# A change to a kernel

A Trainium2 kernel in raw Bass. Each change is traced through the code before it is run; then its result is given, and at the end why.

## The inputs

The reference program's inputs, by name, type and shape:

~~~text
L0_attn_x: float32 [4, 1024, 128]
L0_attn_W_qkv_v: float32 [32, 128]
L0_attn_W_qkv_u: float32 [384, 32]
L0_attn_W_o_v: float32 [32, 128]
L0_attn_W_o_u: float32 [128, 32]
L0_ffn_gate_w1: float32 [128, 128]
L0_ffn_gate_b1: float32 [128]
L0_ffn_gate_w2: float32 [8, 128]
L0_ffn_gate_b2: float32 [8]
L0_ffn_W1: float32 [512, 128]
L0_ffn_b1: float32 [512]
L0_ffn_W2: float32 [128, 512]
L0_ffn_b2: float32 [128]
L0_ffn_TW1: float32 [8, 512, 128]
L0_ffn_Tb1: float32 [8, 512]
L0_ffn_TW2: float32 [8, 128, 512]
L0_ffn_Tb2: float32 [8, 128]
L1_attn_Wq: float32 [128, 128]
L1_attn_Wk: float32 [128, 128]
L1_attn_Wv: float32 [128, 128]
L1_ffn_Wqkv: float32 [6, 128, 3072]
L1_ffn_q_scale: float32 [6, 64]
L1_ffn_k_scale: float32 [6, 64]
L1_ffn_Wo: float32 [6, 1024, 128]
L1_ffn_ln_g: float32 [6, 128]
L1_ffn_ln_b: float32 [6, 128]
L1_ffn_W1: float32 [6, 128, 682]
L1_ffn_b1: float32 [6, 682]
L1_ffn_W2: float32 [6, 341, 128]
L1_ffn_b2: float32 [6, 128]
~~~

## The kernel

This version passes the check below. Parts that the changes do not touch are left out, as marked.

~~~python
from contextlib import ExitStack
import concourse.bass as bass
import numpy as np
from concourse import mybir
F32 = mybir.dt.float32
BF16 = mybir.dt.bfloat16
ALU = mybir.AluOpType
ACT = mybir.ActivationFunctionType
AX_X = mybir.AxisListType.X
P = 128
BATCH, SEQ, DIM = 4, 1024, 128
TOKENS = BATCH * SEQ
# ... lines 13 to 16 left out
HEADS = 16
HD = DIM // HEADS
RANK = 32
FF, EXPERTS = 512, 8
DEPTH, DH, WIN = 6, 64, 32
INNER = HEADS * DH
# ... lines 23 to 32 left out
GROUPS = BATCH * HEADS // GH
SM_SCALE = 1.0 / float(np.sqrt(np.float32(HD)))
FIRST = 1
# ... lines 36 to 58 left out
def layer_norm_dve(nc, dve, stat, resid, sq, sd, out, ln, n, extra=None):
# ... lines 60 to 62 left out
    nc.vector.tensor_tensor(sq[:, :], resid[:, :], resid[:, :], ALU.mult).then_inc(ln["sq"], 1)
    dve.wait_ge(ln["sd"], n + 1 + FIRST)
    nc.vector.reciprocal(sd[:, :], sd[:, :]).then_inc(ln["inv"], 1)
    dve.wait_ge(ln["inv"], n + 1 + FIRST)
    nc.vector.tensor_tensor(out, resid[:, :], sd[:, :], ALU.mult).then_inc(ln["out"], 1)
# ... lines 68 to 70 left out
def build(nc, A, out_dram):
    with ExitStack() as whole:
# ... lines 73 to 96 left out
        with ExitStack() as ctx:
            vals = ctx.enter_context(nc.sbuf_tensor("a1_vals", [P, TILES, HEADS, HD + 1], F32))
# ... lines 99 to 103 left out
        with ExitStack() as ctx:
            vals = ctx.enter_context(nc.sbuf_tensor("a2_vals", [P, TILES, HEADS, HD + 1], F32))
# ... lines 106 to 111 left out
def project(nc, A, tag, XT, X0, vals, q_parts, k_parts, low_rank):
    with ExitStack() as ctx:
# ... lines 114 to 129 left out
        with nc.Block() as block:
# ... lines 131 to 167 left out
            def _(act):
                with act.Fori(0, CHUNKS) as c:
# ... lines 170 to 177 left out
                    nc.scalar.copy(vals[:, ds(c * 4, 4), :, 0:HD],
                                   p_v[:, :, :].rearrange("p t (h d) -> p t h d", h=HEADS)).then_inc(v_kept, 1)
# ... lines 180 to 198 left out
def attention(nc, A, tag, vals, attn, q_parts, k_parts, ident, causal):
    with ExitStack() as ctx:
# ... lines 201 to 234 left out
        scores, exped, weighted = sem("scores"), sem("exped"), sem("weighted")
        o_kept, o_turned, o_inv, o_stored = sem("o_kept"), sem("o_turned"), sem("o_inv"), sem("o_stored")
        v_ready, consts, cast, zeroed = sem("v_ready"), sem("consts", 0), sem("cast"), sem("zeroed")
        m_part2, m_done2 = sem("m_part2"), sem("m_mid")
        with nc.Block() as block:
# ... lines 240 to 269 left out
            def _(dve):
# ... lines 271 to 278 left out
                def half_max(k, g):
                    h, qt, kc, width = chunks[k]
                    dve.wait_ge(maxima, g * NC + (k + 1) + FIRST)
                    nc.vector.reduce_max(mpart[:, h, qt, kc:kc + 1], p_m[:, k % 2, 0:width],
                                         AX_X).then_inc(max_read, 1)
                def finish_maxima(g):
                    dve.wait_ge(max_read, (g + 1) * NC + FIRST)
                    nc.vector.tensor_reduce(mcol[:, :], mpart[:, :, :, :].rearrange("p h q c -> p (h q) c"),
                                            AX_X, ALU.max).then_inc(m_all, 1)
# ... lines 288 to 297 left out
                def keep_out(g, half):
# ... lines 299 to 301 left out
                    nc.vector.tensor_copy(osum[:, :], p_o[:, :]).then_inc(o_kept, 1)
                def normalise(g, half, pos):
                    u = g * 2 + half
                    dve.wait_ge(o_turned, u + 1 + FIRST)
                    nc.vector.reciprocal(rsum[:, :, :],
# ... lines 307 to 310 left out
                    nc.vector.tensor_tensor(
                        dst.rearrange("p a (h d) -> p a h d", h=GH),
                        p_t[:, :, :, 0:HD],
                        rsum[:, :, :].rearrange("p (a h) o -> p a h o", a=4).broadcast_to([P, 4, GH, HD]),
                        ALU.mult).then_inc(o_stored, 1)
# ... lines 316 to 336 left out
            def _(pe):
# ... lines 338 to 357 left out
                def score(s, g, par, pair):
                    hq, kt, c0 = steps[s]
                    pe.wait_ge(exped, (g * (2 * NS) + (2 * s + pair - 1 if s else 0)) + FIRST)
# ... lines 361 to 371 left out
                def weigh(s, g, par):
                    hq, kt, c0 = steps[s]
                    pe.wait_ge(exped, g * (2 * NS) + 2 * s + 2 + FIRST)
                    if s == 0:
                        pe.wait_ge(v_ready, g + 3 + FIRST)
                    if kt == 0:
                        pe.wait_ge(o_kept, g * 2 + hq + FIRST)
# ... lines 379 to 383 left out
                def turn_out(u, maxima_before):
                    pe.wait_ge(o_kept, u + 1 + FIRST)
# ... lines 386 to 422 left out
            def _(act):
# ... lines 424 to 430 left out
                with act.Fori(0, GROUPS // 2) as i:
                    for par in range(2):
                        g = i * 2 + par
                        for s in range(NS):
# ... lines 435 to 437 left out
                            for pair in range(2):
# ... lines 439 to 441 left out
                                nc.scalar.activation(probs[:, s % 2, 2 * pair:2 * pair + 2, c0:CH],
                                                     p_s[:, pair, :, c0:CH], ACT.Exp,
                                                     scale=SM_SCALE).then_inc(exped, 1)
                act.wait_ge(m_stored, (GROUPS + 1) * 48)
def finish(nc, A, tag, XT, X0, attn, ident, ones, eps, xin, low_rank):
    with ExitStack() as ctx:
# ... lines 448 to 451 left out
        turned = sb("turned", [P, CH])
# ... lines 453 to 464 left out
        with nc.Block() as block:
# ... lines 466 to 471 left out
            def _(pe):
                if low_rank:
                    pe.wait_ge(weights, 32)
                with pe.Fori(0, CHUNKS) as c:
# ... lines 476 to 481 left out
                    if low_rank:
                        pe.wait_ge(t_kept, c + 1 + FIRST)
                        nc.tensor.matmul(p_low[0:RANK, :], wdown[:, :], turned[:, :], start=True,
# ... lines 485 to 490 left out
            def _(act):
                with act.Fori(0, CHUNKS) as c:
                    if low_rank:
                        act.wait_ge(t_done, c + 1 + FIRST)
                        nc.scalar.copy(turned[:, :], p_t[:, :]).then_inc(t_kept, 1)
# ... lines 496 to 511 left out
def expert_ffn(nc, A, XT, X0, ones, eps):
    WC = 2 * FF + FF // P + 1
    B1, B2 = 2 * FF, 2 * FF + FF // P
    with ExitStack() as ctx:
# ... lines 516 to 543 left out
        with nc.Block() as block:
# ... lines 545 to 601 left out
            def _(dve):
                dve.wait_ge(weights, 96)
                with dve.Fori(0, BATCH) as b:
# ... lines 605 to 607 left out
                    nc.vector.reduce_sum(htot[:, :], hsum[:, :], AX_X).then_inc(h_tot, 1)
                    dve.wait_ge(h_tot, b + 1 + FIRST)
                    nc.vector.tensor_scalar(hmean[:, :], ones[:, :], htot[:, 0:1], float(DIM) / SEQ, ALU.mult,
                                            ALU.mult).then_inc(h_mean, 1)
# ... lines 612 to 615 left out
                    for e in range(EXPERTS):
                        if e:
                            dve.wait_ge(merged_s, b * EXPERTS + e + FIRST)
                        nc.vector.scalar_tensor_tensor(
                            merged[:, :], experts[:, e, :], gate[:, e:e + 1],
                            (base if e == 0 else merged)[:, :], ALU.mult, ALU.add).then_inc(merged_s, 1)
# ... lines 622 to 629 left out
def windowed(nc, A, XT, ident, ones, eps):
    STEPS = TILES + PADL
    KCH = [(0, P), (P, 2 * P), (2 * P, DI)]
    with ExitStack() as ctx:
        def sb(name, shape, dt=F32):
            return ctx.enter_context(nc.sbuf_tensor(f"w_{name}", shape, dt))
        sem = semaphores(nc, ctx, "w")
        def ps(name, shape):
            return ctx.enter_context(nc.psum_tensor(f"w_{name}", shape, F32))
        wqkv = sb("wqkv", [P, 2, 3 * INNER])
        wo = sb("wo", [P, INNER // P, DIM])
        w1 = sb("w1", [P, 2 * DI])
        w2 = sb("w2", [P, 3, DIM])
        vecs = sb("vecs", [P, 10])
        scales = sb("scales", [P, 4, DH])
        rot = sb("rot", [P, 4, TPB, DH])
        tab = sb("tab", [P, 4, TPB, DH])
        wmask = sb("wmask", [P, TPB, 2 * WIN])
        notfirst = sb("notfirst", [P, TPB])
        xs = sb("xs", [P, P])
        xsv = sb("xsv", [P, P])
        sq = sb("sq", [P, 2, CH])
        qk = sb("qk", [P, 2, HEADS, DH])
        qn = sb("qn", [P, 2, HEADS, DH])
        nrm = sb("nrm", [P, 2 * HEADS])
        rn0 = sb("rn0", [P, 2 * HEADS])
        rnh = sb("rnh", [P, 2 * HEADS])
        rn = sb("rn", [P, 2 * HEADS])
        t1 = sb("t1", [P, 2, HEADS, DH])
        t2 = sb("t2", [P, 2, HEADS, DH])
        qT = sb("qT", [P, HEADS // 2, P])
        kT = sb("kT", [P, HEADS // 2, WIN + P])
        vt = sb("vt", [P, INNER])
        v0 = sb("v0", [P, INNER])
        sm = sb("sm", [P, HEADS, 2 * WIN])
        mx = sb("mx", [P, HEADS])
        den = sb("den", [P, HEADS])
        pd = sb("pd", [P, HEADS, P])
        pT = sb("pT", [P, HEADS, P])
        oT = sb("oT", [P, HEADS // 2, P])
        x1 = sb("x1", [P, P + 1])
        xs2 = sb("xs2", [P, P])
        sq2 = sb("sq2", [P, P])
        rs0 = sb("rs0", [P, P])
        rsh = sb("rsh", [P, P])
        gl = sb("gl", [P, 3, P])
        hid = sb("hid", [P, 3, P])
        b_proj = [ps(f"proj{j}", [P, CH]) for j in range(2)]
        b_s = [ps(f"s{j}", [P, HEADS // 2, 2 * WIN]) for j in range(2)]
        b_t = [ps(f"tb{j}", [P, 4, P]) for j in range(2)]
        b_o = ps("o", [P, 4, P])
        b_c = ps("c", [P, 3, P])
        TURNS = ("q", "k", "p", "pp", "ffn")
        S = {k: sem(k, 0 if k in ("consts", "proj_weights", "out_weights") else FIRST) for k in (
            "consts", "proj_weights", "out_weights", "cleared", "tables", "xs", "xsv", "k_prev", "scored0",
            "scored1", "masked0", "masked1", "mx", "shifted", "exped", "den", "rden", "scaled", "spread",
            "summed0", "summed1", "o_kept0", "o_kept1", "v_prev", "y", "x1", "x1p", "xs2", "mean", "cent",
            "sq2", "var", "lnv", "rs0", "rsv", "rsh", "xr", "xn1", "xn", "out", "x2", "nmax", "lnn", "rn0",
            "rna", "rnh", "rn", "scaled_q", "scaled_k", "cosq", "cosk", "sinq", "sink", "rotq", "rotk",
            *(f"proj{c}" for c in range(6)), *(f"kept{c}" for c in range(6)),
            *(f"squared{c}" for c in range(4)), *(f"normed{c}" for c in range(4)),
            *(f"turn{j}_{w}" for j in range(2) for w in TURNS),
            *(f"free{j}_{w}" for j in range(2) for w in TURNS))}
        with nc.Block() as block:
            @block.sync
            def _(sp):
                sp.dma_start(rot[:, :, :, :], A["c_rot"]).then_inc(S["consts"], 16)
                sp.dma_start(wmask[:, :, :], A["c_wmask"]).then_inc(S["consts"], 16)
                sp.dma_start(notfirst[:, :], A["c_notfirst"]).then_inc(S["consts"], 16)
                for l in range(DEPTH):
                    if l:
                        sp.wait_ge(S["tables"], l + FIRST)
                        sp.wait_ge(S["proj_weights"], 32 * l)
                    if l >= 2:
                        sp.wait_ge(S["proj5"], (l - 1) * STEPS + FIRST)
                    sp.dma_start(wqkv[:, l % 2, :], A["w_qkv"][l]).then_inc(S["proj_weights"], 16)
                    sp.dma_start(scales[:, :, :], A["w_scales"][l]).then_inc(S["proj_weights"], 16)
                    if l:
                        sp.wait_ge(S["x2"], l * STEPS + FIRST)
                    sp.dma_start(wo[:, :, :], A["w_o"][l]).then_inc(S["out_weights"], 16)
                    sp.dma_start(w1[:, :], A["w_1"][l]).then_inc(S["out_weights"], 16)
                    sp.dma_start(w2[:, :, :], A["w_2"][l]).then_inc(S["out_weights"], 16)
                    sp.dma_start(vecs[:, :], A["w_vecs"][l]).then_inc(S["out_weights"], 16)
            @block.gpsimd
            def _(pool):
                for tile in (qT, kT, sm, pd, oT, pT):
                    ms = nc.gpsimd.memset(tile[:, :, :], 0.0)
                for tile in (vt, v0, x1):
                    ms = nc.gpsimd.memset(tile[:, :], 0.0)
                ms = nc.gpsimd.memset(t1[:, :, :, :], 0.0)
                ms.then_inc(S["cleared"], 1)
# ... lines 721 to 730 stand in the diff
                            src = slice(32 - half * 32, 64 - half * 32)
                            op = nc.gpsimd.tensor_tensor(
                                t2[:, 1, :, dst], qn[:, 1, :, src],
                                tab[:, 3, ds(i % TPB, 1), dst].broadcast_to([P, HEADS, 32]), ALU.mult)
                        op.then_inc(S["sink"], 1)
                        pool.wait_ge(S["turn0_k"], n + 1 + FIRST)
                        pool.wait_ge(S["turn1_k"], n + 1 + FIRST)
                        nc.gpsimd.tensor_tensor(
                            t1[:, 1, :, :], qn[:, 1, :, :],
                            tab[:, 2, ds(i % TPB, 1), :].broadcast_to([P, HEADS, DH]),
                            ALU.mult).then_inc(S["cosk"], 1)
                        pool.wait_ge(S["sink"], n + 1 + FIRST)
                        pool.wait_ge(S["cosk"], n + 1 + FIRST)
                        nc.gpsimd.tensor_tensor(t1[:, 1, :, :], t1[:, 1, :, :], t2[:, 1, :, :],
                                                ALU.add).then_inc(S["rotk"], 1)
            @block.tensor
            def _(pe):
                pe.wait_ge(S["cleared"], 1 + FIRST)
                with pe.Fori(0, DEPTH) as l:
                    with pe.Fori(0, STEPS) as i:
                        n = l * STEPS + i
                        def proj(c):
                            if c < 2:
                                pe.wait_ge(S[f"kept{c + 4}"], n + FIRST)
                            else:
                                pe.wait_ge(S[f"kept{c - 2}"], n + 1 + FIRST)
                            if c == 0:
                                pe.wait_ge(S["xs"], n + 1 + FIRST)
                            if c == 4:
                                pe.wait_ge(S["xsv"], n + 1 + FIRST)
                            nc.tensor.matmul(b_proj[c % 2][:, :], (xs if c < 4 else xsv)[:, :],
                                             wqkv[:, ds(l % 2, 1), c * CH:(c + 1) * CH].rearrange("p a f -> p (a f)"),
                                             start=True, stop=True).then_inc(S[f"proj{c}"], 1)
                        def bank_free(j, what):
                            before = TURNS.index(what) - 1
                            pe.wait_ge(S[f"free{j}_{TURNS[before]}"], (n if before < 0 else n + 1) + FIRST)
                        def turn_qk(a):
                            what = TURNS[a]
                            pe.wait_ge(S[("rotq", "rotk")[a]], n + FIRST)
                            src = t1[:, a, :, :].rearrange("p h d -> p (h d)")
                            for j in range(2):
                                bank_free(j, what)
                                for k in range(4):
                                    c0 = (4 * j + k) * P
                                    mm = nc.tensor.transpose(b_t[j][:, k, :], src[:, c0:c0 + P], ident[:, :])
                                mm.then_inc(S[f"turn{j}_{what}"], 1)
                        def turn_p(grp):
                            j, what = grp % 2, ("p", "pp")[grp // 2]
                            if grp == 0:
                                pe.wait_ge(S["spread"], n + 1 + FIRST)
                            bank_free(j, what)
                            for k in range(4):
                                mm = nc.tensor.transpose(b_t[j][:, k, :], pd[:, 4 * grp + k, :], ident[:, :])
                            mm.then_inc(S[f"turn{j}_{what}"], 1)
                        def values(half):
                            if half == 0:
                                for what in ("v_prev", "kept4", "kept5", "free0_pp", "free1_pp"):
                                    pe.wait_ge(S[what], n + 1 + FIRST)
                                pe.wait_ge(S["x1"], n + 1 + FIRST)
                            else:
                                pe.wait_ge(S["o_kept0"], n + 1 + FIRST)
                            for k in range(4):
                                p = 4 * half + k
                                for cols, val in ((slice(WIN, P), vt), (slice(0, WIN), v0)):
                                    for e in range(2):
                                        f = (2 * p + e) * DH
                                        mm = nc.tensor.matmul(b_o[64 * e:64 * e + 64, k, cols],
                                                              val[:, f:f + DH],
                                                              pT[:, e * 8 + p, cols],
                                                              start=True, stop=True)
                            mm.then_inc(S[f"summed{half}"], 1)
                        pe.wait_ge(S["out_weights"], l * 64 + 64)
                        pe.wait_ge(S["o_kept1"], n + FIRST)
                        for p in range(HEADS // 2):
                            mm = nc.tensor.matmul(b_o[:, 0, :], wo[:, p, :], oT[:, p, :], start=p == 0,
                                                  stop=p == HEADS // 2 - 1)
                        mm.then_inc(S["y"], 1)
                        pe.wait_ge(S["proj_weights"], l * 32 + 32)
                        proj(0)
                        turn_qk(0)
                        pe.wait_ge(S["x2"], n + FIRST)
                        pe.wait_ge(S["xs2"], n + 1 + FIRST)
                        nc.tensor.matmul(b_c[:, 0, :], ones[:, :], xs2[:, :], start=True,
                                         stop=True).then_inc(S["mean"], 1)
                        proj(1)
                        turn_qk(1)
                        proj(2)
                        pe.wait_ge(S["free0_k"], n + 1 + FIRST)
                        pe.wait_ge(S["free1_k"], n + 1 + FIRST)
                        pe.wait_ge(S["masked0"], n + FIRST)
                        pe.wait_ge(S["masked1"], n + FIRST)
                        pe.wait_ge(S["sq2"], n + 1 + FIRST)
                        nc.tensor.matmul(b_c[:, 1, :], ones[:, :], sq2[:, :], start=True,
                                         stop=True).then_inc(S["var"], 1)
                        proj(3)
                        for p in range(HEADS // 2):
                            for e in range(2):
                                r = slice(64 * e, 64 * e + 64)
                                for w in range(4):
                                    mm = nc.tensor.matmul(
                                        b_s[e][32 * w:32 * w + 32, p, :], qT[r, p, 32 * w:32 * w + 32],
                                        kT[r, p, 32 * w:32 * w + 64], start=True, stop=True)
                                if p == HEADS // 2 - 1:
                                    mm.then_inc(S[f"scored{e}"], 1)
                        turn_p(0)
                        turn_p(1)
                        proj(4)
                        turn_p(2)
                        turn_p(3)
                        proj(5)
                        pe.wait_ge(S["xn"], n + 1 + FIRST)
                        for j, off in ((0, DI), (1, 0)):
                            bank_free(j, "ffn")
                            for k, (lo, hi) in enumerate(KCH):
                                mm = nc.tensor.matmul(b_t[j][0:hi - lo, k, :], w1[:, off + lo:off + hi],
                                                      xs2[:, :], start=True, stop=True)
                            mm.then_inc(S[f"turn{j}_ffn"], 1)
                        values(0)
                        values(1)
                        pe.wait_ge(S["free1_ffn"], n + 1 + FIRST)
                        for k, (lo, hi) in enumerate(KCH):
                            mm = nc.tensor.matmul(b_c[:, 2, :], w2[0:hi - lo, k, :], hid[0:hi - lo, k, :],
                                                  start=k == 0, stop=k == 2)
                        mm.then_inc(S["out"], 1)
            @block.scalar
            def _(act):
                act.wait_ge(S["cleared"], 1 + FIRST)
                nc.scalar.preload_act_table_set("natural_log_exp_and_others")
                with act.Fori(0, DEPTH) as l:
                    act.wait_ge(S["out_weights"], l * 64 + 64)
                    with act.Fori(0, STEPS) as i:
                        n = l * STEPS + i
                        def keep(c):
                            act.wait_ge(S[f"proj{c}"], n + 1 + FIRST)
                            if c == 0:
                                act.wait_ge(S["scaled_q"], n + FIRST)
                            if c < 2:
                                act.wait_ge(S[f"normed{c + 2}"], n + FIRST)
                            else:
                                act.wait_ge(S[f"normed{c - 2}"], n + 1 + FIRST)
                            nc.scalar.square(sq[:, c % 2, :], b_proj[c % 2][:, :]).then_inc(S[f"squared{c}"], 1)
                            nc.scalar.copy(qk[:, c // 2, 8 * (c % 2):8 * (c % 2) + 8, :].rearrange("p h d -> p (h d)"),
                                           b_proj[c % 2][:, :]).then_inc(S[f"kept{c}"], 1)
                        def turned(what, dst):
                            act.wait_ge(S[f"turn0_{what}"], n + 1 + FIRST)
                            nc.scalar.copy(dst, b_t[0][:, :, :]).then_inc(S[f"free0_{what}"], 1)
                        def spread(windows):
# ... lines 878 to 884 stand in the diff
                                    nc.scalar.copy(pd[r, :, 0:32], sm[r, :, 32:64])
                                else:
                                    op = nc.scalar.copy(pd[r, :, 32 * w - 32:32 * w + 32], sm[r, :, :])
                                if w == 3:
                                    op.then_inc(S["spread"], 1)
                        def o_kept(half):
                            if half == 0:
                                act.wait_ge(S["y"], n + 1 + FIRST)
                            act.wait_ge(S[f"summed{half}"], n + 1 + FIRST)
                            nc.scalar.copy(oT[:, 4 * half:4 * half + 4, :],
                                           b_o[:, :, :]).then_inc(S[f"o_kept{half}"], 1)
                        act.wait_ge(S["scored0"], n + FIRST)
                        act.wait_ge(S["scored1"], n + FIRST)
                        nc.scalar.copy(kT[:, :, 0:WIN], kT[:, :, P:P + WIN]).then_inc(S["k_prev"], 1)
                        act.wait_ge(S["summed1"], n + FIRST)
# ... lines 900 to 916 stand in the diff
                            cols = slice((c - 4) * CH, (c - 3) * CH)
                            act.wait_ge(S[f"proj{c}"], n + 1 + FIRST)
                            nc.scalar.copy(v0[0:WIN, cols], b_proj[c % 2][0:WIN, :])
# ... lines 920 to 937 stand in the diff
            def _(dve):
                dve.wait_ge(S["consts"], 48)
                dve.wait_ge(S["cleared"], 1 + FIRST)
                with dve.Fori(0, DEPTH) as l:
                    dve.wait_ge(S["proj_weights"], l * 32 + 32)
                    dve.wait_ge(S["out_weights"], l * 64 + 64)
                    dve.wait_ge(S["rotk"], l * STEPS + FIRST)
                    for j in range(4):
                        op = nc.vector.tensor_tensor(
                            tab[:, j, :, :], rot[:, j, :, :],
                            scales[:, j:j + 1, :].broadcast_to([P, TPB, DH]), ALU.mult)
                    op.then_inc(S["tables"], 1)
                    with dve.Fori(0, STEPS) as i:
                        n = l * STEPS + i
                        def shifted_tile(dst, lag, done):
                            col = (PADL - lag) * P
                            nc.vector.tensor_copy(dst[0:64, :], XT[0:64, ds(i * P + col, P)])
                            nc.vector.tensor_copy(dst[64:128, 1:P], XT[64:128, ds(i * P + col, P - 1)])
                            nc.vector.tensor_tensor(dst[64:128, 0:1], XT[64:128, ds(i * P + (col - 1), 1)],
                                                    notfirst[64:128, ds((i + TPB - lag) % TPB, 1)],
                                                    ALU.mult).then_inc(S[done], 1)
                        def norms(c):
                            dve.wait_ge(S[f"squared{c}"], n + 1 + FIRST)
                            nc.vector.reduce_sum(nrm[:, 8 * c:8 * c + 8],
                                                 sq[:, c % 2, :].rearrange("p (h d) -> p h d", h=8),
                                                 AX_X).then_inc(S[f"normed{c}"], 1)
                        def turned(what, dst):
                            dve.wait_ge(S[f"turn1_{what}"], n + 1 + FIRST)
                            nc.vector.tensor_copy(dst, b_t[1][:, :, :]).then_inc(S[f"free1_{what}"], 1)
                        dve.wait_ge(S["tables"], l + 1 + FIRST)
                        dve.wait_ge(S["proj3"], n + FIRST)
                        dve.wait_ge(S["x2"], n + FIRST)
                        shifted_tile(xs, 0, "xs")
                        nc.vector.tensor_tensor(x1[64:128, 0:1], x1[64:128, P:P + 1],
                                                notfirst[64:128, ds((i + TPB - 3) % TPB, 1)],
                                                ALU.mult).then_inc(S["x1p"], 1)
                        dve.wait_ge(S["y"], n + 1 + FIRST)
                        dve.wait_ge(S["x1p"], n + 1 + FIRST)
                        nc.vector.tensor_tensor(x1[:, 1:P + 1], XT[:, ds(i * P, P)], b_o[:, 0, :],
                                                ALU.add).then_inc(S["x1"], 1)
# ... lines 978 to 988 stand in the diff
                        dve.wait_ge(S["proj5"], n + FIRST)
                        shifted_tile(xsv, 2, "xsv")
                        norms(1)
                        dve.wait_ge(S["rs0"], n + 1 + FIRST)
                        nc.vector.scalar_tensor_tensor(rsh[:, :], b_c[:, 1, :], eps[:, 0:1], rs0[:, :], ALU.add,
                                                       ALU.mult).then_inc(S["rsv"], 1)
                        nc.vector.tensor_tensor(xs2[:, :], xs2[:, :], rs0[:, :], ALU.mult).then_inc(S["xr"], 1)
                        dve.wait_ge(S["rsv"], n + 1 + FIRST)
                        nc.vector.scalar_tensor_tensor(rsh[:, :], rsh[:, :], -0.5, rs0[:, :], ALU.mult,
                                                       ALU.mult).then_inc(S["rsh"], 1)
                        dve.wait_ge(S["xr"], n + 1 + FIRST)
                        dve.wait_ge(S["rsh"], n + 1 + FIRST)
                        nc.vector.scalar_tensor_tensor(xs2[:, :], rsh[:, :], 1.5, xs2[:, :], ALU.add,
                                                       ALU.mult).then_inc(S["xn1"], 1)
# ... lines 1003 to 1008 stand in the diff
                                dve.wait_ge(S["spread"], n + 1 + FIRST)
                            nc.vector.tensor_tensor(
# ... lines 1011 to 1035 stand in the diff
                        nc.vector.scalar_tensor_tensor(rnh[:, :], rnh[:, :], -0.5, rn0[:, :], ALU.mult,
                                                       ALU.mult).then_inc(S["rnh"], 1)
                        dve.wait_ge(S["rnh"], n + 1 + FIRST)
                        nc.vector.scalar_tensor_tensor(rn[:, :], rnh[:, :], 1.5, rn0[:, :], ALU.add,
                                                       ALU.mult).then_inc(S["rn"], 1)
                        dve.wait_ge(S["rn"], n + 1 + FIRST)
                        dve.wait_ge(S["kept3"], n + 1 + FIRST)
                        dve.wait_ge(S["rotk"], n + FIRST)
                        for a in (1, 0):
                            nc.vector.tensor_tensor(
                                qn[:, a, :, :], qk[:, a, :, :],
                                rn[:, HEADS * a:HEADS * (a + 1)].unsqueeze(2).broadcast_to([P, HEADS, DH]),
                                ALU.mult).then_inc(S[("scaled_q", "scaled_k")[a]], 1)
                        dve.wait_ge(S["turn1_ffn"], n + 1 + FIRST)
                        dve.wait_ge(S["free0_ffn"], n + 1 + FIRST)
                        for k, (lo, hi) in enumerate(KCH):
                            op = nc.vector.scalar_tensor_tensor(
                                hid[0:hi - lo, k, :], b_t[1][0:hi - lo, k, :], vecs[0:hi - lo, 4 + k:5 + k],
                                gl[0:hi - lo, k, :], ALU.add, ALU.mult)
                        op.then_inc(S["free1_ffn"], 1)
                        dve.wait_ge(S["scaled_q"], n + 1 + FIRST)
                        for half in range(2):
                            dst = slice(half * 32, half * 32 + 32)
                            src = slice(32 - half * 32, 64 - half * 32)
                            op = nc.vector.tensor_tensor(
                                t2[:, 0, :, dst], qn[:, 0, :, src],
                                tab[:, 1, ds(i % TPB, 1), dst].broadcast_to([P, HEADS, 32]), ALU.mult)
                        op.then_inc(S["sinq"], 1)
                        dve.wait_ge(S["turn0_q"], n + 1 + FIRST)
                        dve.wait_ge(S["turn1_q"], n + 1 + FIRST)
                        nc.vector.tensor_tensor(
                            t1[:, 0, :, :], qn[:, 0, :, :],
                            tab[:, 0, ds(i % TPB, 1), :].broadcast_to([P, HEADS, DH]),
                            ALU.mult).then_inc(S["cosq"], 1)
                        dve.wait_ge(S["out"], n + 1 + FIRST)
                        nc.vector.scalar_tensor_tensor(
                            XT[:, ds(i * P, P)], b_c[:, 2, :], vecs[:, 2:3], x1[:, 1:P + 1], ALU.add,
                            ALU.add).then_inc(S["x2"], 1)
                        dve.wait_ge(S["cosq"], n + 1 + FIRST)
                        dve.wait_ge(S["sinq"], n + 1 + FIRST)
                        nc.vector.tensor_tensor(t1[:, 0, :, :], t1[:, 0, :, :], t2[:, 0, :, :],
                                                ALU.add).then_inc(S["rotq"], 1)
def last_norm(nc, XT, X0, xin, ones, eps, out_dram):
    with ExitStack() as ctx:
        def sb(name, shape, dt=F32):
            return ctx.enter_context(nc.sbuf_tensor(f"last_{name}", shape, dt))
        sem = semaphores(nc, ctx, "last")
        resid, sq, sd = sb("resid", [P, CH]), sb("sq", [P, CH]), sb("sd", [P, CH])
        stat = ctx.enter_context(nc.psum_tensor("last_stat", [P, 2, CH], F32))
        ln = {k: sem(f"ln_{k}") for k in ("resid", "mean", "sq", "var", "sd", "inv", "cent", "out")}
        stored = sem("stored", 0)
        with nc.Block() as block:
            @block.sync
            def _(sp):
                for c in range(CHUNKS):
                    sp.wait_ge(ln["out"], c + 1 + FIRST)
                    sp.dma_start(out_dram[:, c * CH:(c + 1) * CH],
                                 xin[:, c * CH:(c + 1) * CH]).then_inc(stored, 16)
                sp.wait_ge(stored, CHUNKS * 16)
            @block.tensor
            def _(pe):
                with pe.Fori(0, CHUNKS) as c:
                    layer_norm_pe(nc, pe, stat, ones, resid, sq, ln, c)
            @block.scalar
            def _(act):
                with act.Fori(0, CHUNKS) as c:
                    layer_norm_act(nc, act, stat, sd, eps, ln, c)
            @block.vector
            def _(dve):
                with dve.Fori(0, CHUNKS) as c:
                    dve.wait_ge(ln["out"], c + FIRST)
                    nc.vector.tensor_tensor(resid[:, :], XT[:, ds(c * CH + X0, CH)],
                                            xin[:, ds(c * CH, CH)], ALU.add).then_inc(ln["resid"], 1)
                    layer_norm_dve(nc, dve, stat, resid, sq, sd, xin[:, ds(c * CH, CH)], ln, c)
def shape_constants():
    f32 = np.float32
    ident = np.eye(P, dtype=f32)
    k, q = np.arange(P)[:, None], np.arange(P)[None, :]
    causal = np.stack([ident, np.where(q > k, f32(NEG), f32(0)), np.where(k > q, f32(NEG), f32(0))], 1).astype(f32)
    r = np.arange(P) % WIN
    c = np.arange(WIN)
    before = np.where(c[None, :] < r[:, None], f32(NEG), f32(0))
    own = np.where(c[None, :] > r[:, None], f32(NEG), f32(0))
    wmask = np.repeat(np.concatenate([before, own], 1)[:, None, :], TPB, 1).astype(f32)
    wmask[0:WIN, 0, 0:WIN] = NEG
# ... lines 1121 to 1128 left out
    power = ((t - SEQ // 2) / f32(WIN // 2)).astype(f32)
    scale = (base[None, :] ** power[:, None]).astype(f32)
    scale = np.concatenate([scale, scale], -1)
    cos, sin = np.cos(freqs).astype(f32), np.sin(freqs).astype(f32)
    sin[:, :DH // 2] *= -1
    inv = f32(1.0) / scale
    rot = np.stack([cos * scale * 8, sin * scale * 8, cos * inv, sin * inv], 0).astype(f32)
    rot = rot.reshape(4, TPB, P, DH).transpose(2, 0, 1, 3)
    return {"c_ident": ident, "c_causal": causal, "c_wmask": wmask, "c_notfirst": notfirst, "c_rot": rot}
def layout(i):
    T = lambda a: a.T
    swap = lambda a: np.concatenate([a[:, DH // 2:], a[:, :DH // 2]], 1)
    rep = lambda a: np.broadcast_to(a[..., None, :], a.shape[:-1] + (P,) + a.shape[-1:])
# ... lines 1142 to 1186 left out
~~~

## The check

Each version is built for the chip and then run in the instruction-level simulator with its race detector on. The run must end, and the outputs must be finite and agree with the reference within bounds. A version can fail by a data race, a semaphore race, a deadlock, NaN or inf, wrong values, a read of memory that it has not written, or a refusal by the build. The simulator fills memory that was never written with NaN and refuses most reads of bytes that still belong to an earlier tile. The race detector takes semaphore waits and drains, with what follows from them, as order. Queue order serves between TensorE's matmuls and transposes, except in the row-tile case below; on another engine it does not order a compute instruction's write after an earlier compute instruction's read, whatever the distance. It also counts as data races, when nothing orders them, two engines on one PSUM bank and 32-partition quadrant, reads included; two matmuls from different row tiles of one tiling mode into one bank and quadrant; and two Pool instructions in which different Q7 cores both read or both write the same 16 partitions, the cores being counted from each operand's start partition. A wait on an engine's compute instruction covers its earlier compute instructions. Most reads of SBUF or PSUM bytes last written under another tensor's name are refused, padding included.

## Change 1, to the kernel above

~~~diff
--- before.py
+++ after.py
@@ -721,10 +721,6 @@
                 with pool.Fori(0, DEPTH) as l:
                     with pool.Fori(0, STEPS) as i:
                         n = l * STEPS + i
-                        pool.wait_ge(S["rden"], n + 1 + FIRST)
-                        nc.gpsimd.tensor_tensor(
-                            sm[:, :, :], sm[:, :, :], den[:, :].unsqueeze(2).broadcast_to([P, HEADS, 2 * WIN]),
-                            ALU.mult).then_inc(S["scaled"], 1)
                         pool.wait_ge(S["scaled_k"], n + 1 + FIRST)
                         for half in range(2):
                             dst = slice(half * 32, half * 32 + 32)
@@ -878,7 +874,7 @@
                             for w in windows:
                                 r = slice(32 * w, 32 * w + 32)
                                 if w == 0:
-                                    act.wait_ge(S["scaled"], n + FIRST)
+                                    act.wait_ge(S["scaled"], n + 1 + FIRST)
                                     act.wait_ge(S["turn0_pp"], n + FIRST)
                                     act.wait_ge(S["turn1_pp"], n + FIRST)
                                     nc.scalar.copy(pd[r, :, 96:128], sm[r, :, 0:32])
@@ -900,17 +896,20 @@
                         nc.scalar.copy(v0[96:128, :], vt[96:128, :]).then_inc(S["v_prev"], 1)
                         keep(0)
                         turned("q", qT[:, 0:4, :])
-                        spread((0, 1))
                         keep(1)
                         act.wait_ge(S["k_prev"], n + 1 + FIRST)
                         turned("k", kT[:, 0:4, WIN:WIN + P])
-                        spread((2, 3))
                         keep(2)
                         act.wait_ge(S["var"], n + 1 + FIRST)
                         nc.scalar.activation(rs0[:, :], b_c[:, 1, :], ACT.Ln, bias=eps[:, 0:1]).then_inc(S["lnv"], 1)
                         act.wait_ge(S["lnv"], n + 1 + FIRST)
                         nc.scalar.activation(rs0[:, :], rs0[:, :], ACT.Exp, scale=-0.5).then_inc(S["rs0"], 1)
+                        spread(range(4))
                         keep(3)
+                        act.wait_ge(S["nmax"], n + 1 + FIRST)
+                        nc.scalar.activation(rn0[:, :], nrm[:, :], ACT.Ln).then_inc(S["lnn"], 1)
+                        act.wait_ge(S["lnn"], n + 1 + FIRST)
+                        nc.scalar.activation(rn0[:, :], rn0[:, :], ACT.Exp, scale=-0.5).then_inc(S["rn0"], 1)
                         turned("p", pT[:, 0:4, :])
                         turned("pp", pT[:, 8:12, :])
                         for c in (4, 5):
@@ -920,18 +919,14 @@
                             nc.scalar.copy(vt[:, cols], b_proj[c % 2][:, :]).then_inc(S[f"kept{c}"], 1)
                         act.wait_ge(S["shifted"], n + 1 + FIRST)
                         nc.scalar.activation(sm[:, :, :], sm[:, :, :], ACT.Exp).then_inc(S["exped"], 1)
-                        act.wait_ge(S["nmax"], n + 1 + FIRST)
-                        nc.scalar.activation(rn0[:, :], nrm[:, :], ACT.Ln).then_inc(S["lnn"], 1)
-                        act.wait_ge(S["lnn"], n + 1 + FIRST)
-                        nc.scalar.activation(rn0[:, :], rn0[:, :], ACT.Exp, scale=-0.5).then_inc(S["rn0"], 1)
                         nc.scalar.preload_act_table(ACT.Gelu)
+                        o_kept(0)
                         act.wait_ge(S["turn0_ffn"], n + 1 + FIRST)
                         act.wait_ge(S["free1_ffn"], n + FIRST)
                         for k, (lo, hi) in enumerate(KCH):
                             op = nc.scalar.activation(gl[0:hi - lo, k, :], b_t[0][0:hi - lo, k, :], ACT.Gelu,
                                                       bias=vecs[0:hi - lo, 7 + k:8 + k])
                         op.then_inc(S["free0_ffn"], 1)
-                        o_kept(0)
                         o_kept(1)
                         nc.scalar.preload_act_table_set("natural_log_exp_and_others")
             @block.vector
@@ -978,11 +973,19 @@
                         dve.wait_ge(S["x1"], n + 1 + FIRST)
                         nc.vector.tensor_copy(xs2[0:64, :], x1[0:64, 1:P + 1])
                         nc.vector.tensor_copy(xs2[64:128, :], x1[64:128, 0:P]).then_inc(S["xs2"], 1)
+                        dve.wait_ge(S["exped"], n + FIRST)
+                        nc.vector.reduce_sum(den[:, :], sm[:, :, :], AX_X).then_inc(S["den"], 1)
+                        dve.wait_ge(S["den"], n + 1 + FIRST)
+                        nc.vector.reciprocal(den[:, :], den[:, :]).then_inc(S["rden"], 1)
                         turned("q", qT[:, 4:8, :])
                         dve.wait_ge(S["mean"], n + 1 + FIRST)
                         nc.vector.tensor_tensor(xs2[:, :], xs2[:, :], b_c[:, 0, :], ALU.subtract).then_inc(S["cent"], 1)
                         dve.wait_ge(S["cent"], n + 1 + FIRST)
                         nc.vector.tensor_tensor(sq2[:, :], xs2[:, :], xs2[:, :], ALU.mult).then_inc(S["sq2"], 1)
+                        dve.wait_ge(S["rden"], n + 1 + FIRST)
+                        nc.vector.tensor_tensor(
+                            sm[:, :, :], sm[:, :, :], den[:, :].unsqueeze(2).broadcast_to([P, HEADS, 2 * WIN]),
+                            ALU.mult).then_inc(S["scaled"], 1)
                         dve.wait_ge(S["k_prev"], n + 1 + FIRST)
                         turned("k", kT[:, 4:8, WIN:WIN + P])
                         norms(0)
@@ -1003,6 +1006,7 @@
                         dve.wait_ge(S["xn1"], n + 1 + FIRST)
                         nc.vector.tensor_scalar(xs2[:, :], xs2[:, :], vecs[:, 0:1], vecs[:, 1:2], ALU.mult,
                                                 ALU.add).then_inc(S["xn"], 1)
+                        norms(2)
                         for e in range(2):
                             dve.wait_ge(S[f"scored{e}"], n + 1 + FIRST)
                             if e == 0:
@@ -1011,25 +1015,20 @@
                                 sm[:, 8 * e:8 * e + 8, :], b_s[e][:, :, :],
                                 wmask[:, ds((i + 7) % TPB, 1), :].broadcast_to([P, 8, 2 * WIN]),
                                 ALU.add).then_inc(S[f"masked{e}"], 1)
+                        norms(3)
+                        for c in range(4):
+                            dve.wait_ge(S[f"normed{c}"], n + 1 + FIRST)
+                        nc.vector.tensor_scalar(nrm[:, :], nrm[:, :], 1e-24, None, ALU.max).then_inc(S["nmax"], 1)
                         dve.wait_ge(S["summed1"], n + FIRST)
                         turned("p", pT[:, 4:8, :])
                         dve.wait_ge(S["masked0"], n + 1 + FIRST)
                         dve.wait_ge(S["masked1"], n + 1 + FIRST)
                         nc.vector.reduce_max(mx[:, :], sm[:, :, :], AX_X).then_inc(S["mx"], 1)
+                        turned("pp", pT[:, 12:16, :])
                         dve.wait_ge(S["mx"], n + 1 + FIRST)
                         nc.vector.tensor_tensor(
                             sm[:, :, :], sm[:, :, :], mx[:, :].unsqueeze(2).broadcast_to([P, HEADS, 2 * WIN]),
                             ALU.subtract).then_inc(S["shifted"], 1)
-                        turned("pp", pT[:, 12:16, :])
-                        norms(2)
-                        norms(3)
-                        for c in range(4):
-                            dve.wait_ge(S[f"normed{c}"], n + 1 + FIRST)
-                        nc.vector.tensor_scalar(nrm[:, :], nrm[:, :], 1e-24, None, ALU.max).then_inc(S["nmax"], 1)
-                        dve.wait_ge(S["exped"], n + 1 + FIRST)
-                        nc.vector.reduce_sum(den[:, :], sm[:, :, :], AX_X).then_inc(S["den"], 1)
-                        dve.wait_ge(S["den"], n + 1 + FIRST)
-                        nc.vector.reciprocal(den[:, :], den[:, :]).then_inc(S["rden"], 1)
                         dve.wait_ge(S["rn0"], n + 1 + FIRST)
                         nc.vector.tensor_tensor(rnh[:, :], nrm[:, :], rn0[:, :], ALU.mult).then_inc(S["rna"], 1)
                         dve.wait_ge(S["rna"], n + 1 + FIRST)
~~~

### Trace

1. Hunks in order.
   - Pool loses its wait on `rden` and the `sm *= den` multiply that increments `scaled`.
   - `spread` waits `scaled` at `n + 1 + FIRST` instead of `n + FIRST`.
   - ACT: the two `spread` calls become one `spread(range(4))` after `rs0`. The `rn0` Ln/Exp pair moves up behind `keep(3)`, and `o_kept(0)` moves before the Gelu.
   - DVE early: new wait `exped` at `n + FIRST`, then `den`, `rden`, and after `sq2` the `sm` multiply that increments `scaled`.
   - DVE late: `norms(2)`, `norms(3)`, `nmax` and `turned("pp")` move up. The old `exped`/`den`/`rden` block goes.

2. Does the new order deadlock? PE order in a trip is y, proj0, q turns, mean, proj1, k turns, proj2, var, proj3, scores, p turns 0 and 1, proj4, p turns 2 and 3, proj5, ffn, values, out.
   - `spread` needs `scaled`, which DVE gives before `rsv`. It sits after `rs0`, which needs only `var`.
   - `keep(3)` needs proj3 (needing `kept1`) and `normed1`; both come earlier.
   - DVE `norms(2)` needs `squared2`, from `keep(2)`, before `spread`. DVE `masked0` needs `scored0` and `spread`. `norms(3)` needs `squared3`. `nmax` then frees ACT's `rn0`, which precedes `turned("p")`, which frees bank 0 for p turn 2. No link points back.

3. Does `o_kept(0)` ahead of the Gelu close a cycle? It needs `summed0`. `values(0)` needs `kept4`, `kept5`, both pp frees and `x1`; PE's earlier ffn matmuls need `xn` and the pp frees. None needs the Gelu. `free0_ffn` then lets DVE write `hid`. No cycle.

4. Are the moved accesses ordered?
   - DVE's `masked` write to `sm` follows `dve.wait_ge(S["spread"], n + 1 + FIRST)`, so ACT's reads are over.
   - The `sm` multiply follows `rden`, which covers the `reduce_sum` read.
   - The next `den` write follows `exped`, whose instruction waited `shifted`; that DVE step came after the `spread` wait of its trip, which stood behind `scaled`. The earlier read of `den` is therefore covered.
   - Ln on `nrm` follows `nmax`, which waited all four `normed`. The next trip's `norms(0)` follows DVE's `rn0`, `rna`, `rnh` and `rn` waits.
   - `b_o` is rewritten by `values(1)` only after `o_kept0`.
   No unordered pair appears, and no Pool instruction touches `sm` after the memset.

5. First trip, l = 0, i = 0, n = 0, with `sm` followed by value. `cleared` comes after the Pool memset loop over `(qT, kT, sm, pd, oT, pT)`, so `sm` is 0.0 throughout. DVE's wait `exped` at `0 + FIRST` is met by the initial count, with no Exp done. Before it in this trip DVE writes only `xs`, `x1` and `xs2`. What is the sum? `nc.vector.reduce_sum(den[:, :], sm[:, :, :], AX_X)` gives 0 in every element of `den`.

6. `nc.vector.reciprocal(den[:, :], den[:, :])` then takes 1/0, which is inf. The multiply forms 0 * inf = NaN over all of `sm`. Previously the first `den` came after the first trip's Exp, where each row's maximum gives 1, and `spread` at n = 0 read the plain zeros. No printed line guards the zero sum; the 1e-24 maximum is on `nrm`, not `den`.

7. Is the NaN confined to the warm-up trip? `spread` at n = 0 waits `scaled` at `1 + FIRST`, so it copies NaN into `pd`. The transposes put it in `pT`, `values` contracts over it, `oT` becomes NaN, and `y` at n = 1 makes `x1` NaN. The `x2` write puts it in XT tile 1. The lag of 3 in `notfirst` for `x1` suggests that tiles 0 to 2 are padding. In layer 1 at i = 0, `shifted_tile(xsv, 2, "xsv")` reads tile PADL - 2 = 1, so `vt` is NaN. The rows copied to `v0[96:128]` carry it into i = 1, and `y` at i = 2 makes `x1[:, P]` NaN. At i = 3 the product `x1[64:128, P:P + 1] * notfirst` is NaN even with factor 0, so the first real token is hit.

8. A middle trip, say n = 5, reads an `sm` that Exp filled in trip 4, with row sums of at least 1. The fault belongs to the first trip. The last trip drains in the same way.

9. Forecast: waits and bank accesses trace clean, while the reciprocal of a zero row sum at n = 0 yields inf, then NaN, on every schedule. That ranks first, and it reaches the output through the padding. The expected failure is NaN or inf.

Verdict before the run: it produces NaN or inf (chance of passing: 4 in 100).

### Result

The version produced NaN or inf.

~~~text
NonfiniteError: w_den has 131072 nonfinite elements, 100%
~~~

## Trying a fix

Steps 5 and 6 found it: `den` is 1/0 in the first trip. The message's 131072 is 128 * 16 * 64, `den` as the multiply broadcasts it. The first sum needs positive data; filling `sm` with 1.0 supplies it without another instruction or wait in the loop.

~~~diff
--- before.py
+++ after.py
@@ -714,5 +714,5 @@
             def _(pool):
                 for tile in (qT, kT, sm, pd, oT, pT):
-                    ms = nc.gpsimd.memset(tile[:, :, :], 0.0)
+                    ms = nc.gpsimd.memset(tile[:, :, :], 1.0 if tile is sm else 0.0)
                 for tile in (vt, v0, x1):
                     ms = nc.gpsimd.memset(tile[:, :], 0.0)
~~~

The first sum is 64, so `den` and `sm` both become 1/64. The risk is this nonzero warm-up `sm`: it meets values from padding, likely zero in layer 0, so `oT` should stay zero. Later layers already start with leftover finite probabilities. Later sums are at least 1. No semaphore count or space changes; a hidden ordering fault in the reordered code remains the smaller risk. Chance of passing: 88 in 100.

The patched version passed the check.

The run confirms that a positive first sum removes the nonfinite `den` and that the reordered loop passes; the patched version was not run on a chip. The patch cures the fault at its source and adds no wait. The change is kept whole; only the exact zero weights of the first trip are given up. That padding is zero in layer 0 was a guess at left-out lines, and the pass does not prove it.

## Why change 1 failed

The rule is the code's own arithmetic: a divisor summed from a buffer before that buffer's first producer has run is the sum of its initial fill. Here `den` sums `sm` before the first Exp, so it is 0, and 1/0 is nonfinite. Before the change, `den` was summed only after `exped` at `n + 1 + FIRST`, and `spread` with its wait on `scaled` at `n + FIRST` copied the plain zeros at n = 0. A chip would likely be harmed too, since the divisor is zero on every schedule; not run.

The trace in hindsight. Steps 5 and 6 decided it and hold.

Step 7 gives a false route in "The rows copied to `v0[96:128]` carry it into i = 1, and `y` at i = 2 makes `x1[:, P]` NaN". `v0` feeds only output columns 0 to 31, while `x1[:, P]` takes column 127, which `vt` feeds. In layer 0, trip n = 2 gets NaN in `x1[64:128, 0:1]` through `x1p`, so column 0 of tile 2 turns NaN. Layer 1's `vt` at i = 1 reads that column and poisons column 127. The conclusion stands by that route, not run.

"suggests that tiles 0 to 2 are padding" rests on left-out lines, and so does the value 3 of `PADL` behind "tile PADL - 2 = 1" and the route given here. The patched version keeps the traced order, which settles the order and deadlock doubts in the simulator.

To carry over. When a read, such as this reduction with its reciprocal, moves to the next loop trip, work out the first trip with the buffer's initial fill: a zero fill that was harmless to copy can become a zero divisor.
